# Gather semaphores counted per group instead of per tile, and thinning of cross-engine waits in the pipelined edge loop

A Trainium2 kernel in raw Bass, reviewed for correctness before it was run.

## The reference

~~~python
import numpy as np
import jax
import jax.numpy as jnp
def _softmax(x, axis=-1):
    return jax.nn.softmax(x, axis=axis)
def _gelu(x):
    return jax.nn.gelu(x, approximate=True)
def _silu(x):
    return jax.nn.silu(x)
def _sigmoid(x):
    return jax.nn.sigmoid(x)
def _layernorm(x, axis=-1, eps=1e-05):
    m = jnp.mean(x, axis=axis, keepdims=True)
    v = jnp.var(x, axis=axis, keepdims=True)
    return (x - m) / jnp.sqrt(v + eps)
def _scatter_add(tgt, idx, src, axis=0):
    return tgt.at[idx].add(src)
def _segment_sum(src, seg, n):
    return jax.ops.segment_sum(src, seg, n)
kernel_name = 'mk_gnn_resnorm_d1_gnn_r8_f50dca'
def setup_inputs(seed: int=0):
    np.random.seed(seed)
    _w = jnp.asarray
    def _rec_inputs():
        import jax
        import jax.numpy as jnp
        _gk = jax.random.key(seed)
        x = -0.0001006 + 1 * jax.random.normal(jax.random.fold_in(_gk, 1), (6250, 96), jnp.float32)
        src = jax.random.randint(jax.random.fold_in(_gk, 2), (100000,), 0, 6250, jnp.int32)
        dst = jnp.minimum((6250 * jax.random.uniform(jax.random.fold_in(_gk, 3), (100000,)) ** 2.0).astype(jnp.int32), 49999)
        _o = jnp.argsort(dst, stable=True)
        src = src[_o]
        dst = dst[_o]
        edge_attr_96 = 5.93493e-05 + 1.00006 * jax.random.normal(jax.random.fold_in(_gk, 11), (100000, 96), jnp.float32)
        return (x, src, dst, edge_attr_96)
    x, src, dst, edge_attr_96 = _rec_inputs()
    def _L0_gnn_setup():
        import jax, jax.numpy as jnp
        import numpy as np
        N_NODES = 6250
        N_EDGES = 100000
        IN_DIM = 96
        NUM_HEADS = 8
        HEAD_DIM = IN_DIM // NUM_HEADS
        key = jax.random.key(seed)
        ks = jax.random.split(key, 11)
        s = 1.0 / np.sqrt(IN_DIM)
        return {'x': jax.random.normal(ks[0], (N_NODES, IN_DIM), dtype=jnp.float32), 'edge_index': jax.random.randint(ks[1], (2, N_EDGES), 0, N_NODES, dtype=jnp.int64), 'edge_attr': jax.random.normal(ks[2], (N_EDGES, IN_DIM), dtype=jnp.float32), 'Wq': jax.random.normal(ks[3], (IN_DIM, IN_DIM), dtype=jnp.float32) * s, 'bq': jax.random.normal(ks[4], (IN_DIM,), dtype=jnp.float32) * s, 'Wk': jax.random.normal(ks[5], (IN_DIM, IN_DIM), dtype=jnp.float32) * s, 'bk': jax.random.normal(ks[6], (IN_DIM,), dtype=jnp.float32) * s, 'We': jax.random.normal(ks[7], (IN_DIM, IN_DIM), dtype=jnp.float32) * s, 'be': jax.random.normal(ks[8], (IN_DIM,), dtype=jnp.float32) * s, 'Wv': jax.random.normal(ks[9], (IN_DIM, IN_DIM), dtype=jnp.float32) * s, 'bv': jax.random.normal(ks[10], (IN_DIM,), dtype=jnp.float32) * s}
    _L0_gnn_all = _L0_gnn_setup()
    _L0_gnn_in = {k: v for k, v in _L0_gnn_all.items() if k in ('Wq', 'bq', 'Wk', 'bk', 'We', 'be', 'Wv', 'bv')}
    del _L0_gnn_all
    return {'x': x, 'src': src, 'dst': dst, 'edge_attr_96': edge_attr_96, 'L0_gnn_Wq': _L0_gnn_in['Wq'], 'L0_gnn_bq': _L0_gnn_in['bq'], 'L0_gnn_Wk': _L0_gnn_in['Wk'], 'L0_gnn_bk': _L0_gnn_in['bk'], 'L0_gnn_We': _L0_gnn_in['We'], 'L0_gnn_be': _L0_gnn_in['be'], 'L0_gnn_Wv': _L0_gnn_in['Wv'], 'L0_gnn_bv': _L0_gnn_in['bv']}
def reference(x, src, dst, edge_attr_96, L0_gnn_Wq, L0_gnn_bq, L0_gnn_Wk, L0_gnn_bk, L0_gnn_We, L0_gnn_be, L0_gnn_Wv, L0_gnn_bv):
    import jax
    import jax.numpy as jnp
    def _L0_gnn_ref(x, edge_index, edge_attr, Wq, bq, Wk, bk, We, be, Wv, bv):
        import jax, jax.numpy as jnp
        import numpy as np
        N_NODES = 6250
        N_EDGES = 100000
        IN_DIM = 96
        NUM_HEADS = 8
        HEAD_DIM = IN_DIM // NUM_HEADS
        N = x.shape[0]
        H, D = (NUM_HEADS, HEAD_DIM)
        Q_h = (x @ Wq + bq).reshape(N, H, D)
        K_h = (x @ Wk + bk).reshape(N, H, D)
        V_h = (x @ Wv + bv).reshape(N, H, D)
        E = (edge_attr @ We + be).reshape(-1, H, D)
        src_idx = edge_index[0]
        dst_idx = edge_index[1]
        src = K_h[src_idx]
        dest = Q_h[dst_idx]
        score = src * dest / jnp.sqrt(jnp.asarray(D, x.dtype))
        score = score * E
        score = jnp.exp(jnp.clip(score.sum(-1, keepdims=True), -5.0, 5.0))
        msg = V_h[src_idx] * score
        wV = jax.ops.segment_sum(msg, dst_idx, num_segments=N)
        Z = jax.ops.segment_sum(score, dst_idx, num_segments=N)
        h_out = wV / (Z + 1e-06)
        return h_out.reshape(N, H * D)
    edge_index = jnp.stack([src, dst])
    x = _layernorm(x + _L0_gnn_ref(x, edge_index, edge_attr_96, L0_gnn_Wq, L0_gnn_bq, L0_gnn_Wk, L0_gnn_bk, L0_gnn_We, L0_gnn_be, L0_gnn_Wv, L0_gnn_bv), axis=-1)
    return x
_drawn_inputs = setup_inputs
def setup_inputs(seed=0):
    import zlib
    import numpy as np
    out = dict(_drawn_inputs(seed))
    spreads = {}
    factors = {}
    for name, (base, spread) in spreads.items():
        noise = np.random.default_rng([zlib.crc32(name.encode()), seed]).standard_normal(out[name].shape)
        drawn = base * np.exp(spread * noise) if base else spread * noise
        out[name] = jnp.asarray(drawn.astype(out[name].dtype))
    for name, factor in factors.items():
        out[name] = (out[name] * factor).astype(out[name].dtype)
    return out
~~~

## The kernel before

This version passed the check below.

Parts that the change does not touch are left out, as marked.

~~~python
import math
from contextlib import ExitStack
import numpy as np
import concourse.bass as bass
from concourse import mybir
F32 = mybir.dt.float32
BF16 = mybir.dt.bfloat16
I32 = mybir.dt.int32
U32 = mybir.dt.uint32
ALU = mybir.AluOpType
ACT = mybir.ActivationFunctionType
AX_X = mybir.AxisListType.X
P = 128
N_NODES, N_EDGES = 6250, 100000
HEADS, HEAD_DIM = 8, 12
DIM = HEADS * HEAD_DIM
SUMS = DIM + HEADS
EPS_Z, EPS_NORM, CLIP = 1e-6, 1e-5, 5.0
GROUP_TILES = 4
GROUP = GROUP_TILES * P
GROUPS = -(-N_EDGES // GROUP)
TILES = -(-N_EDGES // P)
EDGES_PADDED = GROUPS * GROUP
PAIRS = GROUPS // 2
QUAD = 4
QUADS = GROUPS // QUAD
WINDOW = 80
EARLY = 9
IN_FLIGHT = 8
NODE_TILES = -(-N_NODES // P)
TABLE_TILES = NODE_TILES + 1
TABLE_ROWS = TABLE_TILES * P
STAGE = 10
STAGES = TABLE_TILES // STAGE
RING_TILES, UNITS_IN_RING = 20, 4
UNIT_FIRST = [*(t + u for t in range(0, TABLE_TILES, 10) for u in (0, 6)), TABLE_TILES]
UNITS = len(UNIT_FIRST) - 1
KVQ = 3 * DIM
X_PARTS = 10
X_PARTS_FROM, X_PARTS_EVERY = 16, 4
SPAN = 512
SPANS = -(-(N_NODES + 1) // SPAN)
ACC_NODES = SPANS * SPAN
FINAL_TILES = 4
STEP_NODES = FINAL_TILES * P
LAST_TILES = 3
FIRST_TILES = [*range(0, NODE_TILES - LAST_TILES, FINAL_TILES), NODE_TILES - LAST_TILES, NODE_TILES]
STEPS = len(FIRST_TILES) - 1
FINAL_RING = 3
KV_RING, EA_RING, REL_RING, QWIN_RING, PICK_RING, MSG_RING = 16, 8, 8, 8, 4, 4
QE_RING = 3
EARLY_UNPACED = 13
PRODUCTS_AHEAD, PACED_BY_PRODUCTS = 4, 13 * GROUP_TILES
LEAD_FIRST, LEAD_LEAST, LEAD_FALLS_EVERY = 13, 4, 8
GENERAL, WINDOWED, STREAMED = 0, 1, 2
IN_RANGE = "the least of node numbers below N_NODES, and of N_NODES where edges are padded"
FINISHED_AFTER = [math.ceil(N_EDGES / GROUP * math.sqrt(first * P / N_NODES) + 0.4) for first in FIRST_TILES[1:STEPS]]
TURNED, WEIGHED, SUMMED, ADDED = 2, 3, 5, 5
LAG_TRANSPOSE, LAG_DIVIDE, LAG_RSTD, LAG_SHIFT, LAG_NORMALISE = 7, 7, 8, 9, 10
STREAMED_STEPS = sum(after + LAG_NORMALISE < GROUPS + ADDED for after in FINISHED_AFTER)
def tiles_of(group):
    return min(GROUP_TILES, TILES - group * GROUP_TILES)
def lead(group):
    return max(LEAD_LEAST, LEAD_FIRST - max(0, group - KV_RING) // LEAD_FALLS_EVERY)
def edges_in(tile):
    return min(P, N_EDGES - tile * P)
def steps_at(group, lag, streamed):
    return [s for s in range(STREAMED_STEPS) if FINISHED_AFTER[s] + lag == group] if streamed else []
def node_bank(step, streamed):
    return (FINISHED_AFTER[step] if streamed and step < STREAMED_STEPS else step) % 2
def in_drain(step, streamed):
    return streamed and step >= STREAMED_STEPS - 1
def steps_left(streamed):
    return range(STREAMED_STEPS if streamed else 0, STEPS)
def tiles_in(step):
    return FIRST_TILES[step + 1] - FIRST_TILES[step]
def stores_of(step):
    first, n = FIRST_TILES[step], tiles_in(step)
    whole = min(n, N_NODES // P - first)
    return [(0, whole, P)] * (whole > 0) + [(whole, 1, N_NODES % P)] * (whole < n)
def stores_before(step):
    return sum(len(stores_of(s)) for s in range(step % FINAL_RING, step, FINAL_RING))
def build(nc, xT, x_rows, src_cols, dst_cols, dst_rows, eaT, weights, biases, ones, out):
    assert GROUPS % QUAD == 0 and TABLE_TILES % STAGE == 0 and STAGE % 2 == 0
    assert all(UNIT_FIRST[u + UNITS_IN_RING] == UNIT_FIRST[u] + RING_TILES for u in range(UNITS - UNITS_IN_RING))
    assert all(first % 2 == 0 for first in UNIT_FIRST)
    assert N_NODES + WINDOW <= ACC_NODES and N_NODES + P <= TABLE_ROWS + 1
    assert all(FIRST_TILES[step] == min(step * FINAL_TILES, NODE_TILES - LAST_TILES)
               for step in range(STREAMED_STEPS + 1))
    assert X_PARTS_FROM + X_PARTS * X_PARTS_EVERY < FINISHED_AFTER[0]
    assert EA_RING == REL_RING == QWIN_RING and WINDOW <= P
    assert PICK_RING > ADDED - WEIGHED and MSG_RING >= ADDED - TURNED and QE_RING > TURNED
    assert FINISHED_AFTER[STREAMED_STEPS - 2] + LAG_DIVIDE < GROUPS + 1 == FINISHED_AFTER[STREAMED_STEPS - 1] + LAG_DIVIDE
    assert STREAMED_STEPS == STEPS - 1 and ADDED == 5 and TURNED == 2 and WEIGHED == 3
    assert SUMS * FINAL_TILES + WINDOW <= 512 and LAG_TRANSPOSE == SUMMED + 2
    assert KV_RING > 2 * SUMMED
    assert EARLY < KV_RING and tiles_of(EARLY) == GROUP_TILES
    kv_table = nc.dram_tensor("kv_table", [TABLE_ROWS, 2 * DIM], F32).ap()
    q_table = nc.dram_tensor("q_table", [TABLE_ROWS, DIM], F32).ap()
    rel_rows_dram = nc.dram_tensor("rel_rows_dram", [GROUPS, GROUP], BF16).ap()
    base_dram = nc.dram_tensor("base_dram", [GROUPS], F32).ap()
    span_dram = nc.dram_tensor("span_dram", [GROUPS], F32).ap()
    with ExitStack() as ctx:
        def sb(name, shape, dt):
            return ctx.enter_context(nc.sbuf_tensor(name, shape, dt))
        def two_banks(name):
            return ctx.enter_context(nc.psum_tensor(name, [P, 2, 512], F32))
        def sem(name):
            return ctx.enter_context(nc.semaphore(name))
# ... lines 110 to 151 left out
        path_i = sb("path_i", [1, 1], I32)
        kv = sb("kv", [P, KV_RING, GROUP_TILES, 2 * DIM], F32)
        ea = sb("ea", [P, EA_RING, GROUP], F32)
        rel_bc = sb("rel_bc", [WINDOW, REL_RING, GROUP], BF16)
# ... lines 156 to 160 left out
        qe_t = sb("qe_t", [DIM, QE_RING, GROUP], F32)
        clipped = sb("clipped", [P, 2, GROUP_TILES, HEADS], F32)
        acc_t = sb("acc_t", [SUMS, ACC_NODES], F32)
        rows_f = acc_t[0:PAIRS, 0:2 * GROUP].rearrange("p (j e) -> p j e", j=2)
# ... lines 165 to 167 left out
        g_q = sb("g_q", [P, GROUP_TILES, DIM], F32)
        g_pick = kv[:, EARLY:].rearrange("p s t d -> p (s t d)")[:, 0:GROUP_TILES * SPAN].rearrange(
            "p (t n) -> p t n", t=GROUP_TILES)
        z_inv = sb("z_inv", [P, FINAL_RING, FINAL_TILES, HEADS], F32)
# ... lines 172 to 182 left out
        score = ps_dve[:, 2 * P:2 * P + 2 * GROUP_TILES * HEADS].rearrange(
            "p (b t h) -> p b t h", b=2, t=GROUP_TILES)
        weight = ps_dve[:, 3 * P:3 * P + GROUP_TILES * HEADS].rearrange("p (t h) -> p t h", t=GROUP_TILES)
        l_x = [sem(f"l_x{i}") for i in range(STAGES)]
        l_w = sem("l_w")
# ... lines 188 to 205 left out
        t_copy = sem("t_copy")
        d_table = [sem(f"d_table{i}") for i in range(UNITS_IN_RING)]
        x_tr = sem("x_tr")
        x_copy = sem("x_copy")
        x_mm = sem("x_mm")
        x_kv = sem("x_kv")
        r_chain = sem("r_chain")
        r_store = sem("r_store")
        r_rel = sem("r_rel")
        r_load = sem("r_load")
        r_cols = sem("r_cols")
        r_ready = sem("r_ready")
        e_kv = [sem(f"e_kv{i}") for i in range(IN_FLIGHT)]
        e_ea = [sem(f"e_ea{i}") for i in range(EA_RING)]
        e_rel = [sem(f"e_rel{i}") for i in range(REL_RING)]
        e_qwin = [sem(f"e_qwin{i}") for i in range(QWIN_RING)]
        e_dist = sem("e_dist")
        e_pt = sem("e_pt")
        e_e = sem("e_e")
        e_q = sem("e_q")
        e_kq = sem("e_kq")
        e_copy = sem("e_copy")
        e_qe = sem("e_qe")
        e_turn = sem("e_turn")
        e_sum = sem("e_sum")
        e_clip = sem("e_clip")
        e_weight = sem("e_weight")
        e_exp = sem("e_exp")
        e_msg = sem("e_msg")
        e_seg = sem("e_seg")
        e_acc = sem("e_acc")
        g_free = sem("g_free")
        g_idx = sem("g_idx")
        g_step = sem("g_step")
        g_gather = sem("g_gather")
        g_ea = sem("g_ea")
        g_e = sem("g_e")
        g_clip = sem("g_clip")
        g_exp = sem("g_exp")
# ... lines 245 to 248 left out
        f_tr = sem("f_tr")
        f_z = sem("f_z")
        f_div = sem("f_div")
        f_hx = sem("f_hx")
        f_stats = sem("f_stats")
        f_moments = sem("f_moments")
        f_log = sem("f_log")
        f_rstd = sem("f_rstd")
        f_shift = sem("f_shift")
        f_y = sem("f_y")
        f_y_last = sem("f_y_last")
        f_out = [sem(f"f_out{i}") for i in range(FINAL_RING)]
        def landing_of(group, t):
            return e_kv[(group * GROUP_TILES + t) % IN_FLIGHT]
        def landed(tile):
            return e_kv[tile % IN_FLIGHT], 16 * (tile // IN_FLIGHT + 1)
        def node_sums(step, streamed):
            bank = ps_eq[step - (STREAMED_STEPS - 1)] if in_drain(step, streamed) else ps_seg[node_bank(step, streamed)]
            return bank[:, WINDOW:WINDOW + FINAL_TILES * SUMS]
        early_cols = EARLY * GROUP_TILES
        kv_store = kv_table.rearrange("(t p) d -> p t d", p=P)
        q_store = q_table.rearrange("(t p) d -> p t d", p=P)
        def path_of(eng):
            eng.wait_ge(r_ready, 1)
            return eng.value_load(path_i[0:1, 0:1], min_val=GENERAL, max_val=STREAMED)
        def bases_of(engine, quad):
            return nc.values_load_multi_w_load_instructions(
                base_i[0:1, quad * QUAD:(quad + 1) * QUAD], engines=[engine], min_val=0, max_val=N_NODES,
                skip_runtime_bounds_check_because=IN_RANGE)[1]
# ... lines 278 to 290 left out
        def _(sp):
# ... lines 292 to 304 left out
            for u in range(UNITS):
                first, end = UNIT_FIRST[u:u + 2]
                slot = first % RING_TILES
                staged = node_stage[:, slot:slot + end - first, :]
                sp.wait_ge(t_copy, end // 2)
                sp.dma_start(kv_store[:, first:end, :], staged[:, :, 0:2 * DIM]).then_inc(d_table[u % UNITS_IN_RING], 16)
# ... lines 311 to 317 left out
            def load_features(group):
                slot = group % EA_RING
                sp.dma_start(ea[0:DIM, slot, :], eaT[:, group * GROUP:(group + 1) * GROUP]).then_inc(e_ea[slot], 16)
            def load_rows(group):
                slot = group % REL_RING
                sp.dma_start(rel_bc[:, slot, :], rel_groups[group:group + 1, :].to_broadcast([WINDOW, GROUP])
                             ).then_inc(e_rel[slot], 16)
            def load_window(group, base):
                sp.dma_start(q_win[0:WINDOW, group % QWIN_RING, :], q_table[bass.ds(base, WINDOW), :]
# ... lines 327 to 332 left out
            def store_result(step):
                slot = step % FINAL_RING
                if step < STEPS - 1:
                    sp.wait_ge(f_y, step + 1)
                else:
                    sp.wait_ge(f_y_last, tiles_in(step))
                for tile, n, rows in stores_of(step):
                    first = (FIRST_TILES[step] + tile) * P
                    sp.dma_start(out[first:first + (n - 1) * P + rows, :].rearrange("(t p) d -> p t d", p=rows),
                                 y[0:rows, slot, tile:tile + n, :]).then_inc(f_out[slot], 16)
            def all_stored():
                for slot in range(FINAL_RING):
                    sp.wait_ge(f_out[slot], 16 * sum(len(stores_of(s)) for s in range(slot, STEPS, FINAL_RING)))
            def windowed(streamed):
                all_tables_stored(sp)
                stored = 0
                sp.wait_ge(c_zero, 3)
                for quad in range(QUADS):
                    for group, base in enumerate(bases_of(mybir.EngineType.SP, quad), quad * QUAD):
                        if group >= EA_RING:
                            sp.wait_ge(e_dist, group - REL_RING + 1)
                            load_rows(group)
                            sp.wait_ge(e_q, group - EA_RING + 1)
                            load_features(group)
                        load_window(group, base)
                    while (streamed and stored < STREAMED_STEPS
                           and FINISHED_AFTER[stored] + LAG_NORMALISE < QUAD * (quad - 2)):
                        store_result(stored)
                        stored += 1
# ... lines 362 to 364 left out
            def general():
                for slot in range(EA_RING):
                    sp.wait_ge(e_ea[slot], 16)
                    sp.wait_ge(e_rel[slot], 16)
                with sp.Fori(0, GROUPS) as group:
                    sp.wait_ge(g_free, group + 1)
# ... lines 371 to 382 left out
        def _(pool):
            nc.gpsimd.memset(ident[:], 0.0).then_inc(c_id0, 1)
            pool.wait_ge(c_id0, 1)
            nc.gpsimd.affine_select(out=ident[:], in_=ident[:], compare_op=ALU.not_equal, fill=1.0, base=0,
                                    pattern=[[-1, P]], channel_multiplier=1).then_inc(c_ident, 1)
            nc.gpsimd.iota(iota_i[:], pattern=[[1, SPAN]], base=0, channel_multiplier=0).then_inc(c_iota, 1)
            nc.gpsimd.iota(part_i[:], pattern=[[1, 1]], base=0, channel_multiplier=1).then_inc(c_iota, 1)
            def gather(rows, table, group, t, semaphore):
                tile = group * GROUP_TILES + t
                n = edges_in(tile)
                pool.indirect_dma_start(rows[0:n, :], None, table,
                                        bass.IndirectOffsetOnAxis(ap=src_idx[0:n, tile:tile + 1], axis=0)
                                        ).then_inc(semaphore, 16)
            def room_for(tile):
                if tile >= IN_FLIGHT:
                    pool.wait_ge(*landed(tile - IN_FLIGHT))
            def gather_early(groups):
                for group in groups:
                    for t in range(GROUP_TILES):
                        made = min((group * GROUP_TILES + t) * 5 // 4 - EARLY_UNPACED, TABLE_TILES // 2)
                        if made > 0:
                            pool.wait_ge(t_mm, made)
                        room_for(group * GROUP_TILES + t)
                        gather(kv[:, group, t, 0:DIM], x_rows, group, t, landing_of(group, t))
            def keep_pace(group, t):
                round_ = group - lead(group)
                if group * GROUP_TILES + t < PACED_BY_PRODUCTS:
                    pool.wait_ge(x_mm, min(2 * EARLY, PRODUCTS_AHEAD + (group - EARLY) * GROUP_TILES + t))
                if t == 1 and round_ >= ADDED:
                    pool.wait_ge(e_acc, round_ - ADDED + 1)
                if t == 2 and round_ + 1 >= 0:
                    pool.wait_ge(e_qe, round_ + 2)
                if t == 3 and round_ + 1 >= TURNED:
                    pool.wait_ge(e_kq, round_ + 1 - TURNED + 1)
            pool.wait_ge(l_src_early, 16)
            gather_early(range(EARLY - 1))
            path = path_of(pool)
            gather_early(range(EARLY - 1, EARLY))
            pool.wait_ge(l_src, 16)
            def windowed(streamed):
                all_tables_stored(pool)
                for group in range(EARLY, GROUPS):
                    slot = group % KV_RING
                    if group >= KV_RING:
                        pool.wait_ge(e_msg, group - KV_RING + 1)
                    for t in range(tiles_of(group)):
                        keep_pace(group, t)
                        room_for(group * GROUP_TILES + t)
                        gather(kv[:, slot, t, :], kv_table, group, t, landing_of(group, t))
            def general():
                all_tables_stored(pool)
                pool.wait_ge(l_dst, 16)
                pool.wait_ge(x_kv, 2 * EARLY)
                with pool.Fori(0, GROUPS) as group:
                    pool.wait_ge(g_free, group + 1)
                    cols = bass.ds(group * GROUP_TILES, GROUP_TILES)
                    nc.gpsimd.tensor_copy(g_src[:], src_idx[:, cols]).then_inc(g_idx, 1)
                    nc.gpsimd.tensor_copy(g_dst[:], dst_idx[:, cols]).then_inc(g_idx, 1)
                    pool.wait_ge(g_idx, group * 2 + 2)
                    pool.sem_inc(g_step, 1)
                    for t in range(GROUP_TILES):
                        pool.indirect_dma_start(
                            kv[:, 0, t, :], None, kv_table,
                            bass.IndirectOffsetOnAxis(ap=g_src[:, t:t + 1], axis=0)).then_inc(g_gather, 16)
                        pool.indirect_dma_start(
                            g_q[:, t, :], None, q_table,
                            bass.IndirectOffsetOnAxis(ap=g_dst[:, t:t + 1], axis=0)).then_inc(g_gather, 16)
            by_path(pool, path, windowed, general)
        @block.scalar
        def _(act):
            act.dma_start(rows_i[:], dst_rows).then_inc(l_rows, 16)
            act.dma_start(x_t[DIM:DIM + 1, :], ones[0:1, :]).then_inc(c_xones, 16)
            act.dma_start(dst_idx[:], dst_cols).then_inc(l_dst, 16)
            act.dma_start(early_t[DIM:DIM + 1, :, :], ones[0:1, 0:2 * GROUP]).then_inc(c_ones, 16)
            nc.scalar.preload_act_table_set("natural_log_exp_and_others")
            for pair in range(TABLE_TILES // 2):
                tile = 2 * pair
                if tile in UNIT_FIRST[UNITS_IN_RING:]:
                    u = UNIT_FIRST.index(tile) - UNITS_IN_RING
                    act.wait_ge(d_table[u % UNITS_IN_RING], 32 * (u // UNITS_IN_RING + 1))
                act.wait_ge(t_mm, pair + 1)
                nc.scalar.copy(node_stage[:, tile % RING_TILES:tile % RING_TILES + 2, :], ps_table[pair % 4][:, :, 0:KVQ]
                               ).then_inc(t_copy, 1)
            def early_kv(group):
                for half in range(2):
                    act.wait_ge(x_mm, 2 * group + half + 1)
                    nc.scalar.copy(kv[:, group, 2 * half:2 * half + 2, :],
                                   ps_early_kv[(2 * group + half) % 4][:, 0:4 * DIM].rearrange(
                                       "p (t d) -> p t d", t=2)).then_inc(x_kv, 1)
            act.wait_ge(c_zero, 3)
            act.dma_start(ea[DIM:DIM + 1, :, :], ones[0:1, 0:EA_RING * GROUP]).then_inc(c_ones_ea, 16)
            for group in range(EARLY):
                early_kv(group)
            act.wait_ge(c_float, 2)
            path = path_of(act)
            def load_x_by_node(part):
                tiles = slice(part * TABLE_TILES // X_PARTS, (part + 1) * TABLE_TILES // X_PARTS)
                act.dma_start(x_n[:, tiles, :], x_rows.rearrange("(t p) d -> p t d", p=P)[:, tiles, :]
                              ).then_inc(l_xn, 16)
            def make_pick_t(group):
                n = tiles_of(group) * P
                slot, b = group % REL_RING, group % 2
                act.wait_ge(e_rel[slot], 16 * (group // REL_RING + 1))
                if group >= 3:
                    act.wait_ge(e_q, group - 2)
                nc.scalar.activation(distance[:, b, 0:n], rel_bc[:, slot, 0:n], ACT.Abs,
                                     bias=neg_part[0:WINDOW, :]).then_inc(e_dist, 1)
                act.wait_ge(e_dist, group + 1)
                nc.scalar.activation(pick_t[0:WINDOW, group % 3, 0:n], distance[:, b, 0:n], ACT.Relu,
                                     bias=1.0, scale=-1.0).then_inc(e_pt, 1)
            def copy_features(group):
                n = tiles_of(group) * P
                act.wait_ge(e_e, group + 1)
                nc.scalar.copy(e_t[:, group % 2, 0:n], ps_eq[2 * group % 3][0:DIM, 0:n]).then_inc(e_copy, 1)
            def exponentials(group):
                n = tiles_of(group)
                act.wait_ge(e_clip, group + 1)
                nc.scalar.activation(weight[:, 0:n, :], clipped[:, group % 2, 0:n, :], ACT.Exp).then_inc(e_weight, 1)
                nc.scalar.activation(msg[:, group % MSG_RING, 0:n, DIM:SUMS], clipped[:, group % 2, 0:n, :], ACT.Exp
                                     ).then_inc(e_exp, 1)
            def deviations(step):
                s, n = step % FINAL_RING, tiles_in(step)
                act.wait_ge(f_moments, FIRST_TILES[step + 1])
                nc.scalar.activation(log_var[:, s, 0:n], moments[:, s, 0:n, 1], ACT.Ln, bias=eps_norm[:]
                                     ).then_inc(f_log, 1)
                act.wait_ge(f_log, step + 1)
                nc.scalar.activation(rstd[:, s, 0:n], log_var[:, s, 0:n], ACT.Exp, scale=-0.5).then_inc(f_rstd, 1)
            def normalise(step):
                s, n = step % FINAL_RING, tiles_in(step)
                act.wait_ge(f_shift, step + 1)
                if step >= FINAL_RING:
                    act.wait_ge(f_out[s], 16 * stores_before(step))
                for t in range(n):
                    last = nc.scalar.activation(y[:, s, t, :], h[:, s, t, :], ACT.Identity,
# ... lines 517 to 523 left out
            def windowed(streamed):
# ... lines 525 to 528 left out
                for group in range(GROUPS + ADDED - TURNED):
# ... lines 530 to 535 left out
                    part, between = divmod(group - X_PARTS_FROM, X_PARTS_EVERY)
                    if 0 <= part < X_PARTS and between == 0:
                        load_x_by_node(part)
                    for step in steps_at(group + TURNED, LAG_RSTD, streamed):
# ... lines 540 to 543 left out
            def general():
                for part in range(X_PARTS):
                    load_x_by_node(part)
                with act.Fori(0, GROUPS) as group:
                    act.wait_ge(g_clip, group + 1)
                    nc.scalar.activation(msg[:, 0, :, DIM:SUMS], clipped[:, 0], ACT.Exp).then_inc(g_exp, 1)
                finish_nodes(range(STEPS))
            by_path(act, path, windowed, general)
        @block.vector
        def _(dve):
# ... lines 554 to 607 left out
                                      ).then_inc(x_copy, 1)
            for group in range(EARLY):
                early_copy(group)
            dve.wait_ge(x_copy, EARLY)
            nc.vector.tensor_copy(window_iota, iota[:, 0:WINDOW]).then_inc(c_window, 1)
            dve.wait_ge(c_acc, 1)
            dve.wait_ge(c_window, 1)
            path = path_of(dve)
            def make_pick(group):
                n = tiles_of(group)
                if group >= ADDED - WEIGHED + 1:
                    dve.wait_ge(e_acc, group - (ADDED - WEIGHED))
                dve.wait_ge(e_weight, group + 1)
                rel = rel_f[:, group * GROUP_TILES:group * GROUP_TILES + n]
                nc.vector.tensor_tensor(pick[:, group % PICK_RING, 0:n, :],
                                        window_iota.unsqueeze(1).to_broadcast([P, n, WINDOW]),
                                        rel.unsqueeze(2).to_broadcast([P, n, WINDOW]), ALU.is_equal)
            def queries_times_features(group):
                n = tiles_of(group) * P
                dve.wait_ge(e_copy, group + 1)
                dve.wait_ge(e_q, group + 1)
                nc.vector.tensor_tensor(qe_t[:, group % QE_RING, 0:n], e_t[:, group % 2, 0:n],
                                        ps_eq[(2 * group + 1) % 3][0:DIM, 0:n], ALU.mult).then_inc(e_qe, 1)
            def times_keys(group):
                n, slot = tiles_of(group), group % KV_RING
                for t in range(n):
                    dve.wait_ge(*landed(group * GROUP_TILES + t))
                if group < EARLY:
                    dve.wait_ge(x_kv, 2 * group + 2)
                dve.wait_ge(e_turn, group + 1)
                nc.vector.tensor_tensor(kq[:, group % 2, 0:n, :], kv[:, slot, 0:n, 0:DIM],
                                        ps_qe[group % 2][:, 0:n * DIM].rearrange("p (t d) -> p t d", t=n),
                                        ALU.mult).then_inc(e_kq, 1)
            def sum_heads(group):
                n = tiles_of(group)
                dve.wait_ge(e_kq, group + 1)
                nc.vector.tensor_reduce(score[:, group % 2, 0:n, :],
                                        kq[:, group % 2, 0:n, :].rearrange("p t (h d) -> p t h d", h=HEADS),
                                        axis=AX_X, op=ALU.add).then_inc(e_sum, 1)
            def clip(group):
                n = tiles_of(group)
                dve.wait_ge(e_sum, group + 1)
                nc.vector.tensor_scalar(clipped[:, group % 2, 0:n, :], score[:, group % 2, 0:n, :],
                                        CLIP, -CLIP, ALU.min, ALU.max).then_inc(e_clip, 1)
            def weigh_v(group):
                n = tiles_of(group)
                dve.wait_ge(e_exp, group + 1)
                m = msg[:, group % MSG_RING, 0:n, :]
                nc.vector.tensor_tensor(
                    m[:, :, 0:DIM].rearrange("p t (h d) -> p t h d", h=HEADS),
                    kv[:, group % KV_RING, 0:n, DIM:2 * DIM].rearrange("p t (h d) -> p t h d", h=HEADS),
                    weight[:, 0:n, :].unsqueeze(3).to_broadcast([P, n, HEADS, HEAD_DIM]), ALU.mult
                ).then_inc(e_msg, 1)
            bases = {}
# ... lines 662 to 670 left out
            def heads(a):
                return a.rearrange("p t (h d) -> p t h d", h=HEADS)
            def divisors(step, streamed):
                n, s = tiles_in(step), step % FINAL_RING
# ... lines 675 to 702 left out
            def sums_in(step, streamed):
                n = tiles_in(step)
                return node_sums(step, streamed)[:, 0:n * SUMS].rearrange("p (t c) -> p t c", t=n)
            def shifts(step):
                n, s = tiles_in(step), step % FINAL_RING
# ... lines 708 to 725 left out
            def windowed(streamed):
# ... lines 727 to 748 left out
                if streamed:
                    drain()
                else:
                    finish_nodes(steps_left(streamed), streamed)
            def drain():
# ... lines 754 to 773 left out
            def general():
# ... lines 775 to 778 left out
                with dve.Fori(0, GROUPS) as group:
# ... lines 780 to 786 left out
                    dve.wait_ge(g_gather, group * (32 * GROUP_TILES) + 32 * GROUP_TILES)
                    then(nc.vector.tensor_tensor(kq[:, 0], g_q[:], kv[:, 0, :, 0:DIM], ALU.mult))
                    dve.wait_ge(g_e, group + 1)
                    then(nc.vector.tensor_tensor(kq[:, 1], kq[:, 0], ps_eq[0][:, 0:GROUP_TILES * DIM].rearrange(
                        "p (t d) -> p t d", t=GROUP_TILES), ALU.mult))
                    then(nc.vector.tensor_reduce(score[:, 0], heads(kq[:, 1]), axis=AX_X, op=ALU.add))
                    then(nc.vector.tensor_scalar(clipped[:, 0], score[:, 0], CLIP, -CLIP, ALU.min, ALU.max))
                    dve.sem_inc(g_clip, 1)
                    dve.wait_ge(g_exp, group + 1)
                    m = msg[:, 0]
                    then(nc.vector.tensor_tensor(
                        heads(m[:, :, 0:DIM]), heads(kv[:, 0, :, DIM:2 * DIM]),
                        m[:, :, DIM:SUMS].unsqueeze(3).to_broadcast([P, GROUP_TILES, HEADS, HEAD_DIM]), ALU.mult))
                    for span in range(SPANS):
# ... lines 801 to 812 left out
        def _(pe):
            pe.wait_ge(c_xones, 16)
            pe.wait_ge(c_wq, 1)
            for tile in range(TABLE_TILES):
                pair, half = divmod(tile, 2)
                if tile % STAGE == 0:
                    pe.wait_ge(l_x[tile // STAGE], 16)
                if half == 0 and pair >= 4:
                    pe.wait_ge(t_copy, pair - 3)
                last = nc.tensor.matmul(ps_table[pair % 4][:, half, 0:KVQ], x_t[:, tile * P:(tile + 1) * P], w_kvq,
                                        start=True, stop=True)
                if half == 1:
                    last.then_inc(t_mm, 1)
            pe.wait_ge(c_ident, 1)
            def early_transpose(group):
                for t in range(GROUP_TILES):
                    pe.wait_ge(*landed(group * GROUP_TILES + t))
                if group >= 2:
                    pe.wait_ge(x_copy, group - 1)
                for t in range(GROUP_TILES):
                    last = nc.tensor.transpose(ps_early_t[group % 2][0:DIM, t * P:(t + 1) * P],
                                               kv[:, group, t, 0:DIM], ident[:])
                last.then_inc(x_tr, 1)
            def early_products(group):
                pe.wait_ge(x_copy, group + 1)
                for half in range(2):
                    if 2 * group + half >= 4:
                        pe.wait_ge(x_kv, 2 * group + half - 3)
                    for j in range(2):
# ... lines 842 to 853 left out
            pe.wait_ge(c_ones_ea, 16)
            path = path_of(pe)
            def features_and_queries(group):
                n = tiles_of(group) * P
                slot = group % QWIN_RING
                pe.wait_ge(e_ea[slot], 16 * (group // EA_RING + 1))
                if group >= 2:
                    pe.wait_ge(e_qe, group - 1)
                nc.tensor.matmul(ps_eq[2 * group % 3][0:DIM, 0:n], w_e,
                                 ea[:, slot, 0:n], start=True, stop=True
                                 ).then_inc(e_e, 1)
                pe.wait_ge(e_qwin[slot], 16 * (group // QWIN_RING + 1))
                pe.wait_ge(e_pt, group + 1)
                if group:
                    pe.wait_ge(e_copy, group)
                nc.tensor.matmul(ps_eq[(2 * group + 1) % 3][0:DIM, 0:n], q_win[:, slot, :], pick_t[:, group % 3, 0:n],
                                 start=True, stop=True).then_inc(e_q, 1)
            def turn(group):
                if group + TURNED >= GROUPS:
                    pe.wait_ge(e_qe, group + 1)
                if group >= 2:
                    pe.wait_ge(e_kq, group - 1)
                for t in range(tiles_of(group)):
                    last = nc.tensor.transpose(ps_qe[group % 2][:, t * DIM:(t + 1) * DIM],
                                               qe_t[:, group % QE_RING, t * P:(t + 1) * P], ident[0:DIM, 0:DIM])
                last.then_inc(e_turn, 1)
            def segment_sums(group, streamed):
                n = tiles_of(group)
                pe.wait_ge(e_msg, group + 1)
                if group >= 2:
# ... lines 884 to 891 left out
            def sums_by_node(step, streamed):
                for t in range(tiles_in(step)):
                    tile = FIRST_TILES[step] + t
                    last = nc.tensor.transpose(node_sums(step, streamed)[:, t * SUMS:(t + 1) * SUMS],
                                               acc_t[:, tile * P:(tile + 1) * P], ident[0:SUMS, 0:SUMS])
                last.then_inc(f_tr, 1)
            def sums_left(steps, streamed):
                for step in steps:
                    done = max(step - 1, steps[0])
                    if done and not streamed:
                        pe.wait_ge(f_div, done)
                    sums_by_node(step, streamed)
# ... lines 904 to 932 left out
def kernel(x, src, dst, edge_attr_96, L0_gnn_Wq, L0_gnn_bq, L0_gnn_Wk, L0_gnn_bk, L0_gnn_We, L0_gnn_be,
# ... lines 934 to 936 left out
    x, src, dst, edge_attr = (np.asarray(a) for a in (x, src, dst, edge_attr_96))
    x_rows = np.zeros((TABLE_ROWS, DIM), x.dtype)
    x_rows[:N_NODES] = x
    ea_t = np.zeros((DIM, EDGES_PADDED), edge_attr.dtype)
    ea_t[:, :N_EDGES] = edge_attr.T
# ... lines 942 to 957 left out
    ap = {n: nc.dram_tensor(n, a.shape, mybir.dt.from_np(a.dtype), kind="ExternalInput").ap()
          for n, a in arrays.items()}
    out = nc.dram_tensor("out", [N_NODES, DIM], F32, kind="ExternalOutput").ap()
# ... lines 961 to 965 left out
~~~

## The change

The change lowers the number of semaphore instructions that Pool, ACT, DVE and PE execute per group of 512 edges. The row gathers now share two semaphores, one per group parity, so a consumer waits once per group instead of once per tile. Waits that other waits already cover are dropped: the ring-slot wait on `e_msg` once the gather lead is short, the `e_q` and `e_pt` handshakes around `pick_t`, and the separate `e_weight` signal, since `weigh_v` already waits for `e_exp`. The arithmetic and the buffers stay the same.

~~~diff
--- before.py
+++ after.py
@@ -25,9 +25,9 @@
 QUAD = 4
 QUADS = GROUPS // QUAD
 WINDOW = 80
 EARLY = 9
-IN_FLIGHT = 8
+GROUPS_IN_FLIGHT = 2
 NODE_TILES = -(-N_NODES // P)
 TABLE_TILES = NODE_TILES + 1
 TABLE_ROWS = TABLE_TILES * P
 STAGE = 10
@@ -50,9 +50,9 @@
 KV_RING, EA_RING, REL_RING, QWIN_RING, PICK_RING, MSG_RING = 16, 8, 8, 8, 4, 4
 QE_RING = 3
 EARLY_UNPACED = 13
 PRODUCTS_AHEAD, PACED_BY_PRODUCTS = 4, 13 * GROUP_TILES
-LEAD_FIRST, LEAD_LEAST, LEAD_FALLS_EVERY = 13, 4, 8
+LEAD_FIRST, LEAD_LEAST, LEAD_FALLS_EVERY, LEAD_IMPLIES_SLOT = 13, 4, 8, 12
 GENERAL, WINDOWED, STREAMED = 0, 1, 2
 IN_RANGE = "the least of node numbers below N_NODES, and of N_NODES where edges are padded"
 FINISHED_AFTER = [math.ceil(N_EDGES / GROUP * math.sqrt(first * P / N_NODES) + 0.4) for first in FIRST_TILES[1:STEPS]]
 TURNED, WEIGHED, SUMMED, ADDED = 2, 3, 5, 5
@@ -214,9 +214,9 @@
         r_rel = sem("r_rel")
         r_load = sem("r_load")
         r_cols = sem("r_cols")
         r_ready = sem("r_ready")
-        e_kv = [sem(f"e_kv{i}") for i in range(IN_FLIGHT)]
+        e_kv = [sem(f"e_kv{i}") for i in range(GROUPS_IN_FLIGHT)]
         e_ea = [sem(f"e_ea{i}") for i in range(EA_RING)]
         e_rel = [sem(f"e_rel{i}") for i in range(REL_RING)]
         e_qwin = [sem(f"e_qwin{i}") for i in range(QWIN_RING)]
         e_dist = sem("e_dist")
@@ -228,9 +228,8 @@
         e_qe = sem("e_qe")
         e_turn = sem("e_turn")
         e_sum = sem("e_sum")
         e_clip = sem("e_clip")
-        e_weight = sem("e_weight")
         e_exp = sem("e_exp")
         e_msg = sem("e_msg")
         e_seg = sem("e_seg")
         e_acc = sem("e_acc")
@@ -257,12 +256,13 @@
         f_shift = sem("f_shift")
         f_y = sem("f_y")
         f_y_last = sem("f_y_last")
         f_out = [sem(f"f_out{i}") for i in range(FINAL_RING)]
-        def landing_of(group, t):
-            return e_kv[(group * GROUP_TILES + t) % IN_FLIGHT]
-        def landed(tile):
-            return e_kv[tile % IN_FLIGHT], 16 * (tile // IN_FLIGHT + 1)
+        def landing_of(group):
+            return e_kv[group % GROUPS_IN_FLIGHT]
+        def landed(group):
+            tiles = sum(tiles_of(g) for g in range(group % GROUPS_IN_FLIGHT, group + 1, GROUPS_IN_FLIGHT))
+            return e_kv[group % GROUPS_IN_FLIGHT], 16 * tiles
         def node_sums(step, streamed):
             bank = ps_eq[step - (STREAMED_STEPS - 1)] if in_drain(step, streamed) else ps_seg[node_bank(step, streamed)]
             return bank[:, WINDOW:WINDOW + FINAL_TILES * SUMS]
         early_cols = EARLY * GROUP_TILES
@@ -392,19 +392,19 @@
                 n = edges_in(tile)
                 pool.indirect_dma_start(rows[0:n, :], None, table,
                                         bass.IndirectOffsetOnAxis(ap=src_idx[0:n, tile:tile + 1], axis=0)
                                         ).then_inc(semaphore, 16)
-            def room_for(tile):
-                if tile >= IN_FLIGHT:
-                    pool.wait_ge(*landed(tile - IN_FLIGHT))
+            def room_for(group):
+                if group >= GROUPS_IN_FLIGHT:
+                    pool.wait_ge(*landed(group - GROUPS_IN_FLIGHT))
             def gather_early(groups):
                 for group in groups:
+                    room_for(group)
                     for t in range(GROUP_TILES):
                         made = min((group * GROUP_TILES + t) * 5 // 4 - EARLY_UNPACED, TABLE_TILES // 2)
                         if made > 0:
                             pool.wait_ge(t_mm, made)
-                        room_for(group * GROUP_TILES + t)
-                        gather(kv[:, group, t, 0:DIM], x_rows, group, t, landing_of(group, t))
+                        gather(kv[:, group, t, 0:DIM], x_rows, group, t, landing_of(group))
             def keep_pace(group, t):
                 round_ = group - lead(group)
                 if group * GROUP_TILES + t < PACED_BY_PRODUCTS:
                     pool.wait_ge(x_mm, min(2 * EARLY, PRODUCTS_AHEAD + (group - EARLY) * GROUP_TILES + t))
@@ -422,14 +422,14 @@
             def windowed(streamed):
                 all_tables_stored(pool)
                 for group in range(EARLY, GROUPS):
                     slot = group % KV_RING
-                    if group >= KV_RING:
+                    if group >= KV_RING and lead(group - 1) >= LEAD_IMPLIES_SLOT:
                         pool.wait_ge(e_msg, group - KV_RING + 1)
+                    room_for(group)
                     for t in range(tiles_of(group)):
                         keep_pace(group, t)
-                        room_for(group * GROUP_TILES + t)
-                        gather(kv[:, slot, t, :], kv_table, group, t, landing_of(group, t))
+                        gather(kv[:, slot, t, :], kv_table, group, t, landing_of(group))
             def general():
                 all_tables_stored(pool)
                 pool.wait_ge(l_dst, 16)
                 pool.wait_ge(x_kv, 2 * EARLY)
@@ -482,10 +482,8 @@
             def make_pick_t(group):
                 n = tiles_of(group) * P
                 slot, b = group % REL_RING, group % 2
                 act.wait_ge(e_rel[slot], 16 * (group // REL_RING + 1))
-                if group >= 3:
-                    act.wait_ge(e_q, group - 2)
                 nc.scalar.activation(distance[:, b, 0:n], rel_bc[:, slot, 0:n], ACT.Abs,
                                      bias=neg_part[0:WINDOW, :]).then_inc(e_dist, 1)
                 act.wait_ge(e_dist, group + 1)
                 nc.scalar.activation(pick_t[0:WINDOW, group % 3, 0:n], distance[:, b, 0:n], ACT.Relu,
@@ -496,9 +494,9 @@
                 nc.scalar.copy(e_t[:, group % 2, 0:n], ps_eq[2 * group % 3][0:DIM, 0:n]).then_inc(e_copy, 1)
             def exponentials(group):
                 n = tiles_of(group)
                 act.wait_ge(e_clip, group + 1)
-                nc.scalar.activation(weight[:, 0:n, :], clipped[:, group % 2, 0:n, :], ACT.Exp).then_inc(e_weight, 1)
+                nc.scalar.activation(weight[:, 0:n, :], clipped[:, group % 2, 0:n, :], ACT.Exp)
                 nc.scalar.activation(msg[:, group % MSG_RING, 0:n, DIM:SUMS], clipped[:, group % 2, 0:n, :], ACT.Exp
                                      ).then_inc(e_exp, 1)
             def deviations(step):
                 s, n = step % FINAL_RING, tiles_in(step)
@@ -616,9 +614,8 @@
             def make_pick(group):
                 n = tiles_of(group)
                 if group >= ADDED - WEIGHED + 1:
                     dve.wait_ge(e_acc, group - (ADDED - WEIGHED))
-                dve.wait_ge(e_weight, group + 1)
                 rel = rel_f[:, group * GROUP_TILES:group * GROUP_TILES + n]
                 nc.vector.tensor_tensor(pick[:, group % PICK_RING, 0:n, :],
                                         window_iota.unsqueeze(1).to_broadcast([P, n, WINDOW]),
                                         rel.unsqueeze(2).to_broadcast([P, n, WINDOW]), ALU.is_equal)
@@ -629,10 +626,9 @@
                 nc.vector.tensor_tensor(qe_t[:, group % QE_RING, 0:n], e_t[:, group % 2, 0:n],
                                         ps_eq[(2 * group + 1) % 3][0:DIM, 0:n], ALU.mult).then_inc(e_qe, 1)
             def times_keys(group):
                 n, slot = tiles_of(group), group % KV_RING
-                for t in range(n):
-                    dve.wait_ge(*landed(group * GROUP_TILES + t))
+                dve.wait_ge(*landed(group))
                 if group < EARLY:
                     dve.wait_ge(x_kv, 2 * group + 2)
                 dve.wait_ge(e_turn, group + 1)
                 nc.vector.tensor_tensor(kq[:, group % 2, 0:n, :], kv[:, slot, 0:n, 0:DIM],
@@ -824,10 +820,9 @@
                 if half == 1:
                     last.then_inc(t_mm, 1)
             pe.wait_ge(c_ident, 1)
             def early_transpose(group):
-                for t in range(GROUP_TILES):
-                    pe.wait_ge(*landed(group * GROUP_TILES + t))
+                pe.wait_ge(*landed(group))
                 if group >= 2:
                     pe.wait_ge(x_copy, group - 1)
                 for t in range(GROUP_TILES):
                     last = nc.tensor.transpose(ps_early_t[group % 2][0:DIM, t * P:(t + 1) * P],
@@ -862,11 +857,12 @@
                 nc.tensor.matmul(ps_eq[2 * group % 3][0:DIM, 0:n], w_e,
                                  ea[:, slot, 0:n], start=True, stop=True
                                  ).then_inc(e_e, 1)
                 pe.wait_ge(e_qwin[slot], 16 * (group // QWIN_RING + 1))
-                pe.wait_ge(e_pt, group + 1)
                 if group:
                     pe.wait_ge(e_copy, group)
+                else:
+                    pe.wait_ge(e_pt, 1)
                 nc.tensor.matmul(ps_eq[(2 * group + 1) % 3][0:DIM, 0:n], q_win[:, slot, :], pick_t[:, group % 3, 0:n],
                                  start=True, stop=True).then_inc(e_q, 1)
             def turn(group):
                 if group + TURNED >= GROUPS:
~~~

## The check

The check is the build for the chip, then a run in the instruction-level simulator with its race detector on. The run must end, and the outputs must be finite and agree with the reference within bounds. The ways it can end:

A. it passes
B. a data race: two accesses to the same memory (SBUF, PSUM or DRAM) that nothing orders, a PSUM bank conflict among them
C. a semaphore race: a wait that different increments can meet, or an increment or clear that is not ordered with a wait and can change what the wait sees
D. deadlock or hang: instructions wait on each other for ever, whether the build finds the cycle, the simulator stops, or the run times out
E. NaN or inf turns up in an output or on the way
F. wrong values: finite, but they differ from the reference by more than the check allows
G. a read of memory that was never written or still holds another tile's data, or an access out of bounds
H. the build refuses the kernel: no space, an operand or instruction that the hardware rules do not allow, or a check of the builder such as low-precision accumulation
I. the chip stops the program with an error

## The review, before the run

**Gather counts (safe).** There are 196 groups, and the last has two tiles.
- `landed(group)` asks for 16 × every tile of that parity up to the group. That is 64 per full group; the last odd group asks for 16 × 390 = 6240.
- `room_for(group)` makes Pool see all of group-2 before it issues on the same semaphore, so later increments cannot stand in for missing ones.
- At most eight gathers are in flight, as before, and gather completion depends on no consumer, so no cycle appears.
- Several DMAs on one semaphore, waited for in full, already occur with `d_table` and `f_out`.

**`kv` ring reuse (safe).** The `e_msg` wait remains for groups 16 to 32 and goes from 33 on, where `lead(group-1) <= 11`.
- Before tile 0 of such a group, `keep_pace(group-1, 2)` has waited for `e_qe >= round_+2`, with `round_ = group-1-lead`.
- `queries_times_features(round_+1)` follows DVE round `round_`, which holds `weigh_v(round_-3)`.
- With lead 11 that is `weigh_v(group-15)`, one past the needed `group-16`. Shorter leads give more room.

**`pick_t` (probably safe).** Dropping `e_pt` needs `make_pick_t(g)` to precede `copy_features(g-1)` on ACT. The special case for group 0 fits that order.
- Dropping `e_q` needs `copy_features(g-2)` to precede `make_pick_t(g)`. Its wait `e_e >= g-1` then follows query matmul g-3 in PE order.
- The ACT loop body is not shown, so some doubt remains.

**`weight` as data (safe).** `e_exp` sits on the second Exp, and ACT finishes in order, so `weigh_v` still sees `weight`. The kernel already relies on in-order completion: `make_pick` carries no increment, and PE learns of it through `e_msg`.

**The bank of `weight` (least trusted).** The only consumer of `e_weight` was `make_pick`, which does not read `weight`. A wait there makes sense only for the bank.
- `score` and `weight` are slices of `ps_dve`. Three banks of `ps_eq`, two of `ps_qe` and two of `ps_seg` appear to leave one bank for it.
- `window_iota` is copied from `iota`, which already exists in SBUF, and is used as a bare view. It is almost certainly another slice of `ps_dve`, chosen so that `make_pick` has only one SBUF input.
- The Trainium skill's page "PSUM — Partial Sum Buffer" says that two engines on one bank and quadrant collide even at different columns, so ACT writing `weight` and DVE reading `window_iota` need an order.

ACT may write `weight` for group g any time after `clip(g)`. DVE's next wait that names this work is `e_exp` in `weigh_v(g)`, but `make_pick(g)` must precede `weigh_v(g)`. Its only remaining wait is `e_acc >= g-2`, DVE's own counter.

In steady state an indirect order may exist. `make_pick(g)` runs in round g+3, and `queries_times_features(g+3)` waits for `e_copy >= g+4`. If ACT issues `exponentials(g)` before `copy_features(g+3)`, that wait covers the write.

The cover ends with the last features. For g = 193, 194 and 195 the rounds are 196 to 198, where no `queries_times_features` runs.
- `times_keys` in those rounds waits for `landed` and `e_turn`, and PE's `turn` waits only for DVE counters and older copies. Neither names the exponentials.
- The streamed steps do not help. The steps finishing after 186 and 190 have `LAG_SHIFT` rounds 195 and 199, outside 196 to 198.
- `turn` has a tail case, `if group + TURNED >= GROUPS`; `make_pick` has none.

So at least three pairs of accesses to the `ps_dve` bank are unordered, and every group is if ACT copies features first. The values would probably still be right, so this shows as a reported race.

**Other.** No shapes, dtypes or numerics change. No read of unwritten memory appears.

Chances: A 33%, B 57%, C 4%, D 2%, E 0.5%, F 1.5%, G 1%, H 0.5%, I 0.5%.

Forecast: B.

## The result

The version failed with a data race.

~~~text
PsumBankConflict: PSUM bank conflict (core 0): DVE READ(ps_last) and the earlier Activation WRITE(ps_last) both use PSUM bank 7, partitions 0-31, and nothing orders them: the earlier instruction is Activation instruction #63 and engine DVE is only synchronized with Activation instructions through #62. Two engines may not access one 2048-byte PSUM bank within the same 32-partition quadrant at the same time, reads included and whether or not their bytes overlap (here partitions 0-127 on Activation and 0-127 on DVE): the bank is one single-ported RAM per partition and the hardware does not arbitrate. On trn2 the NEFF runs to completion and NRT reports TRAINIUM_NC_ERROR_TYPE_PSUM_COLLISION (NRT_EXEC_COMPLETED_WITH_ERR, code 1004), a colliding read can return corrupted data and a colliding Activation or DVE write is mostly dropped; measured for every pairing of a PE write, an Activation read or write and a DVE read or write in one block, clean across quadrants and across banks. Order the two with a semaphore wait, or put them on different banks. (neuron-cc's scheduler fences such pairs, in a pass concourse does not run; Tile serializes the accesses to each PSUM bank.)
Prior Instruction I-10986 : ACT Activation wait:S[e_clip]>=1 out=[dt.float32@ps_last_set+896:[[1024, 128], [1, 32]]] in=[dt.float32@clipped_set:[[64, 128], [1, 32]], 0, 1, 0] func=ActivationFunctionType.Exp 
Current Instruction I-15013 : DVE TensorTensor out=[dt.float32@node_stage_set+3968:[[5760, 128], [1, 320]]] in=[dt.float32@ps_last_set+512:[[1024, 128], [0, 4], [1, 80]], dt.float32@rel_f_set:[[784, 128], [1, 4], [0, 80]]] op=AluOpType.is_equal 
~~~

## The repair

A later version passed the same check. Against the failing version:

~~~diff
--- before.py
+++ after.py
@@ -223,18 +223,19 @@
         e_pt = sem("e_pt")
         e_e = sem("e_e")
         e_q = sem("e_q")
         e_kq = sem("e_kq")
         e_copy = sem("e_copy")
         e_qe = sem("e_qe")
         e_turn = sem("e_turn")
         e_sum = sem("e_sum")
         e_clip = sem("e_clip")
+        e_weight = sem("e_weight")
         e_exp = sem("e_exp")
         e_msg = sem("e_msg")
         e_seg = sem("e_seg")
         e_acc = sem("e_acc")
         g_free = sem("g_free")
         g_idx = sem("g_idx")
         g_step = sem("g_step")
         g_gather = sem("g_gather")
         g_ea = sem("g_ea")
@@ -489,19 +490,19 @@
                 nc.scalar.activation(pick_t[0:WINDOW, group % 3, 0:n], distance[:, b, 0:n], ACT.Relu,
                                      bias=1.0, scale=-1.0).then_inc(e_pt, 1)
             def copy_features(group):
                 n = tiles_of(group) * P
                 act.wait_ge(e_e, group + 1)
                 nc.scalar.copy(e_t[:, group % 2, 0:n], ps_eq[2 * group % 3][0:DIM, 0:n]).then_inc(e_copy, 1)
             def exponentials(group):
                 n = tiles_of(group)
                 act.wait_ge(e_clip, group + 1)
-                nc.scalar.activation(weight[:, 0:n, :], clipped[:, group % 2, 0:n, :], ACT.Exp)
+                nc.scalar.activation(weight[:, 0:n, :], clipped[:, group % 2, 0:n, :], ACT.Exp).then_inc(e_weight, 1)
                 nc.scalar.activation(msg[:, group % MSG_RING, 0:n, DIM:SUMS], clipped[:, group % 2, 0:n, :], ACT.Exp
                                      ).then_inc(e_exp, 1)
             def deviations(step):
                 s, n = step % FINAL_RING, tiles_in(step)
                 act.wait_ge(f_moments, FIRST_TILES[step + 1])
                 nc.scalar.activation(log_var[:, s, 0:n], moments[:, s, 0:n, 1], ACT.Ln, bias=eps_norm[:]
                                      ).then_inc(f_log, 1)
                 act.wait_ge(f_log, step + 1)
                 nc.scalar.activation(rstd[:, s, 0:n], log_var[:, s, 0:n], ACT.Exp, scale=-0.5).then_inc(f_rstd, 1)
@@ -609,18 +610,19 @@
             dve.wait_ge(x_copy, EARLY)
             nc.vector.tensor_copy(window_iota, iota[:, 0:WINDOW]).then_inc(c_window, 1)
             dve.wait_ge(c_acc, 1)
             dve.wait_ge(c_window, 1)
             path = path_of(dve)
             def make_pick(group):
                 n = tiles_of(group)
                 if group >= ADDED - WEIGHED + 1:
                     dve.wait_ge(e_acc, group - (ADDED - WEIGHED))
+                dve.wait_ge(e_weight, group + 1)
                 rel = rel_f[:, group * GROUP_TILES:group * GROUP_TILES + n]
                 nc.vector.tensor_tensor(pick[:, group % PICK_RING, 0:n, :],
                                         window_iota.unsqueeze(1).to_broadcast([P, n, WINDOW]),
                                         rel.unsqueeze(2).to_broadcast([P, n, WINDOW]), ALU.is_equal)
             def queries_times_features(group):
                 n = tiles_of(group) * P
                 dve.wait_ge(e_copy, group + 1)
                 dve.wait_ge(e_q, group + 1)
                 nc.vector.tensor_tensor(qe_t[:, group % QE_RING, 0:n], e_t[:, group % 2, 0:n],
~~~

## Which parts matter

Each of these was run through the same check:

- only the part of the repair at lines 232 to 232 (from `e_exp = sem("e_exp")`) of the failing version: failed with a data race, as before
- the repair without its part at lines 498 to 498 (from `nc.scalar.activation(weight[:, 0:n, :], clipped[:, group % 2, 0:n, :],`) of the failing version: deadlocked ("DeadlockException: Deadlock detected! / simulate(): machine quiescent with 37 timeline(s) still parked — deadlock: /   core 0 I-10995: parked on SemWait { wait: SyncWait { sync_type: semaphore, id: 174, ant_name: Some("e_clip"), wait_mode: sem_ge_imm, wait_value: Some(2), wait_reg: None }, receive_overhead_ns: 8 }")
- the repair without its part at lines 618 to 618 (from `rel = rel_f[:, group * GROUP_TILES:group * GROUP_TILES + n]`) of the failing version: failed with a data race, as before

## Why

**The fault.** Two lines were removed that formed one handshake: the `.then_inc(e_weight, 1)` on the first Exp in `exponentials`, and `dve.wait_ge(e_weight, group + 1)` in `make_pick`. `make_pick` never reads `weight`, so the wait looks idle as a data dependency. It ordered two accesses to one PSUM bank.

**The bank.** In the message both accesses go to `ps_last`, whose rows are 1024 fp32 elements, that is two banks of 512.
- ACT writes 32 elements from offset 896. That is `weight`, defined as `ps_dve[:, 3 * P:3 * P + GROUP_TILES * HEADS]`. With 3 × 128 = 384, `ps_dve` begins at element 512.
- DVE reads 80 elements from offset 512, which is `window_iota`.
- Both ranges lie in elements 512 to 1023, the bank the message calls bank 7. The bytes are disjoint: 512 to 591 against 896 to 927.

**The trip.** The ACT instruction carries `wait:S[e_clip]>=1`. In `exponentials` the wait is `act.wait_ge(e_clip, group + 1)`, so this is group 0. The DVE instruction reads `rel_f_set` with no offset, and its row has 784 = 196 × 4 columns. Provided `rel_f` starts at the beginning of that tensor, this is `make_pick(0)`.

**The order.** `make_pick(0)` skips its `e_acc` wait, because `group >= ADDED - WEIGHED + 1` means group 3 or later. With `e_weight` gone it has no wait of its own. The next DVE wait on these Exps is `dve.wait_ge(e_exp, group + 1)` in `weigh_v`. The message says DVE had synchronized with ACT through #62, while the write is #63. No earlier wait, direct or through another engine, covered the write.

**The repair.** It restores three lines: the declaration, the increment on the Exp that writes `weight`, and the wait in front of the `is_equal`.
- With only the declaration, a data race was reported, as before.
- Without the wait, a data race was reported, as before.
- Without the increment, the run deadlocked. `make_pick(0)` waits for `e_weight` to reach 1 and nothing raises it. ACT is parked on `e_clip` reaching 2, which is `exponentials(1)`, and only `clip(1)` on DVE supplies that. This fits `clip(1)` standing after `make_pick(0)` in DVE's stream; the lines that set that order are left out.

So increment and wait are both needed, and the declaration only lets them exist. This is a cure: `make_pick` does not read the bank until the ACT write of that group has completed.

**What has nothing to do with it.** The repair touches nothing else. The two group semaphores for gathers, `landed` and `room_for` per group, the conditional `e_msg` wait, and the dropped `e_q` and `e_pt` waits all stay in the version that passed.

**Not settled.** The detector reported one pair. Whether later groups, or the last ones, were also unordered was not shown, nor which instruction ACT #62 was. Moving `window_iota` to another bank, or letting `make_pick` wait on `e_exp`, could also order or separate this pair; neither was run.

## On a chip

It can do harm on a chip: if the two accesses overlap in time, the Trainium skill's page "PSUM — Partial Sum Buffer" says the run ends with status 1004, a colliding read mostly returns wrong data, even at disjoint columns of one bank, and a write that collided only with a read landed intact. Here that could spoil `pick`. No chip run is shown, so how often the two would overlap is open.

## The review in hindsight

The review chose the right letter and the right cause. The deciding step was "The only consumer of `e_weight` was `make_pick`, which does not read `weight`. A wait there makes sense only for the bank." From the bare view `window_iota` it then inferred a slice of `ps_dve`, and the message confirms that the view lies in the bank of `weight`.

Its numbers went to the last three groups, while the report names group 0. The indirect order that "may exist" in steady state did not cover that group. That step depended on the call order on ACT and on DVE, which is among the lines left out, and the review kept the other case open with "every group is if ACT copies features first".

"The values would probably still be right" is not settled by any run shown, and it does not carry over to a chip, where the PSUM page says that colliding reads mostly return wrong data.

## What to carry to other kernels

Before deleting a wait whose consumer does not read the producer's data, list every PSUM operand of the instructions that the wait orders, those behind it on the waiting engine included, and compare bank and quadrant, not bytes alone. A later wait on a later instruction of the same engine does not protect accesses that come before that wait. When a signal is restored, put back the increment and the wait together: here the wait alone deadlocked, and leaving the wait out raced again.
